# A change to a kernel

A Trainium2 kernel in raw Bass. Each change is traced through the code before it is run; then its result is given, and at the end why.

## The inputs

From the reference program:

~~~python
kernel_name = 'mk_prb_d1_jaxref_r4_eb16c9'
_drawn_inputs = setup_inputs
def setup_inputs(seed: int=0):
    np.random.seed(seed)
    _w = jnp.asarray
    def _L0_attn_setup():
        import jax, jax.numpy as jnp
        import numpy as np
        D_MODEL = 256
        STATE_DIM = 64
        BATCH = 4
        SEQ_LEN = 1024
        key = jax.random.key(seed)
        k_u, k_B, k_C = jax.random.split(key, 3)
        u = jax.random.normal(k_u, (BATCH, SEQ_LEN, D_MODEL), dtype=jnp.float32)
        log_lambda = jnp.linspace(2.94, 4.6, STATE_DIM, dtype=jnp.float32)
        B_w = jax.random.normal(k_B, (STATE_DIM, D_MODEL), dtype=jnp.float32) / np.sqrt(D_MODEL)
        C_w = jax.random.normal(k_C, (D_MODEL, STATE_DIM), dtype=jnp.float32) / np.sqrt(STATE_DIM)
        D = jnp.ones((D_MODEL,), dtype=jnp.float32)
        return {'u': u, 'log_lambda': log_lambda, 'B_w': B_w, 'C_w': C_w, 'D': D}
    _L0_attn_in = _L0_attn_setup()
    def _L0_ffn_setup():
        import jax, jax.numpy as jnp
        import numpy as np
        B, S, D, E, F = (4, 512, 256, 8, 1024)
        MIN_CAPACITY = 4
        def _make_waff():
            g = D // E
            scale = E / D
            w = np.zeros((E, D), np.float32)
            for i in range(E):
                w[i, i * g:(i + 1) * g] = scale
            return jnp.asarray(w)
        key = jax.random.key(seed)
        ks = jax.random.split(key, 6)
        inputs = jax.random.normal(ks[0], (B, S, D), dtype=jnp.float32)
        W1 = jax.random.normal(ks[1], (E, D, F), dtype=jnp.float32) * (1.0 / np.sqrt(D))
        b1 = jnp.zeros((E, F), dtype=jnp.float32)
        W2 = jax.random.normal(ks[2], (E, F, D), dtype=jnp.float32) * (1.0 / np.sqrt(F))
        b2 = jnp.zeros((E, D), dtype=jnp.float32)
        return {'inputs': inputs, 'waff': _make_waff(), 'W1': W1, 'b1': b1, 'W2': W2, 'b2': b2, 'affinity_threshold': jnp.float32(0.5)}
    _L0_ffn_in = _L0_ffn_setup()
    _d = {'L0_attn_u': _L0_attn_in['u'], 'L0_attn_log_lambda': _L0_attn_in['log_lambda'], 'L0_attn_B_w': _L0_attn_in['B_w'], 'L0_attn_C_w': _L0_attn_in['C_w'], 'L0_attn_D': _L0_attn_in['D'], 'L0_ffn_waff': _L0_ffn_in['waff'], 'L0_ffn_W1': _L0_ffn_in['W1'], 'L0_ffn_b1': _L0_ffn_in['b1'], 'L0_ffn_W2': _L0_ffn_in['W2'], 'L0_ffn_b2': _L0_ffn_in['b2'], 'L0_ffn_affinity_threshold': _L0_ffn_in['affinity_threshold']}
    _x0 = _d['L0_attn_u']
    _d['L0_attn_u'] = jax.random.normal(jax.random.fold_in(jax.random.key(seed), 1), (16, 512, 256), dtype=_x0.dtype)
    del _x0
    return _d
def setup_inputs(seed=0):
    import zlib
    import numpy as np
    out = dict(_drawn_inputs(seed))
    spreads = {'L0_attn_D': (1.0, 0.2), 'L0_ffn_b1': (0.0, 0.302), 'L0_ffn_b2': (0.0, 0.1)}
    factors = {}
    for name, (base, spread) in spreads.items():
        noise = np.random.default_rng([zlib.crc32(name.encode()), seed]).standard_normal(out[name].shape)
        drawn = base * np.exp(spread * noise) if base else spread * noise
        out[name] = jnp.asarray(drawn.astype(out[name].dtype))
    for name, factor in factors.items():
        out[name] = (out[name] * factor).astype(out[name].dtype)
    return out
~~~

## The kernel

This version passes the check below. Parts that the changes do not touch are left out, as marked.

~~~python
import concourse.bass as bass
from concourse import mybir
from contextlib import ExitStack
F32 = mybir.dt.float32
F16 = mybir.dt.float16
I32 = mybir.dt.int32
ACT = mybir.ActivationFunctionType
ALU = mybir.AluOpType
AX = mybir.AxisListType
P = 128
def moe_ssm_kernel(nc, u, log_lambda, B_w, C_w, D_w, waff, W1, b1, W2, b2, threshold, out, xn_dram, base_dram, num_dram):
    B, S, D = u.shape
# ... lines 13 to 17 left out
    TOKENS = B * S
# ... lines 19 to 22 left out
    NS = TOKENS // P + E + PAIRED - 1
    NT = NS // 2
    LEFT = 2 * (NT - MIXED)
# ... lines 26 to 28 left out
    QD = Q * D
    assert N == 64 and B * E == P and K * F == C * D and PAIRS == E and NS % 2 == 0 and NT % 2 == 0 and E - PAIRED <= 2 * MIXED
# ... lines 31 to 40 left out
    base_v = base_dram.rearrange("(b p q) d -> p b (q d)", p=P, q=Q)
    out_rows = out.rearrange("b s d -> (b s) d")
# ... lines 43 to 45 left out
    with ExitStack() as ctx:
        def sb(name, cols, dt=F32, rows=P):
            return ctx.enter_context(nc.sbuf_tensor(name, [rows, cols], dt))
# ... lines 49 to 64 left out
        c_bc = sb("c_bc", D)
# ... lines 66 to 83 left out
        inv_out = sb("inv_out", E)
# ... lines 85 to 89 left out
        idx_x = sb("idx_x", 8, I32)
        idx_b = sb("idx_b", 8, I32)
# ... lines 92 to 117 left out
        g_bc = part(work, 4 * QD, E * D)
# ... lines 119 to 132 left out
        mask_slot = part(work, o, NS)
# ... lines 134 to 136 left out
        tile_expert = part(work, o + 2 * MIXED, NT).bitcast(I32)
        o += 2 * MIXED + NT
# ... lines 139 to 143 left out
        tcmp = part(work, 3 * TE, NT * E)
# ... lines 145 to 147 left out
        junk = g_bc[:, 0:UW // 2].bitcast(F16)
        b1_all = g_bc[:, UW // 2:UW // 2 + E * P]
# ... lines 150 to 153 left out
        def raw_at(n):
            return {14: g_bc, 15: part(area, (UNITS - 1) * UW, UW)}.get(n, raw[n % 4])
# ... lines 156 to 163 left out
        HW = C * W
# ... lines 165 to 168 left out
        yr = [part(ring, 3 * HW + n * 2 * D, 2 * D) for n in range(2)]
        og = [part(ring, 3 * HW + (2 + n) * 2 * D, 2 * D) for n in range(2)]
        bg = [part(work, n * 2 * D, 2 * D) for n in range(2)]
        xg = [part(work, 2 * QD + n * 2 * D, 2 * D) for n in range(2)]
        xhi, xlo = [[part(work, 3 * QD + (2 * m + n) * D, D).bitcast(F16).rearrange("p (k t) -> p k t", k=K)
                     for n in range(2)] for m in range(2)]
        def psum(name, cols):
            return ctx.enter_context(nc.psum_tensor(name, [P, cols], F32))
        ps_t = psum("ps_t", 2 * S)
        ps_bu0 = psum("ps_bu0", S)
        ps_bu1 = psum("ps_bu1", S)
        ps_y = psum("ps_y", QD)
        ps_num = psum("ps_num", TE)
        ps_g = psum("ps_g", TE)
        ps_bu = [ps_bu0, ps_bu1]
        AFF_AT = TE - 1
        ps_h = [ps_t[:, 0:512], ps_t[:, 512:1024], ps_y[:, 0:512], ps_y[:, 512:1024]]
        CQ = C // 4
        QW = CQ * W
        ps_x = [ps_num, ps_g]
        ps_o = ps_bu
        s = {n: sem(n) for n in (
            "p_early", "p_late", "consts", "pe_const", "dve_const", "act_const", "lam_exp",
            "x_in0", "x_in1", "x_in2", "x_in3", "x_in4", "x_in5", "x_in6", "x_in7", "x_in8",
            "w_in0", "w_in1", "w_in2", "w_in3", "w_late0", "w_late1",
            "ve_ok", "std", "rstd_ok", "xn_ok", "xt_ok", "xt_out", "bu_ok", "scan_ok", "num_ok", "y_ok", "dx_ok", "base_ok",
            "xn_out0", "xn_out1", "xn_out2", "xn_out3", "xn_out4", "xn_out5", "xn_out6", "xn_out7",
            "base_out0", "base_out1", "base_out2", "base_out3", "base_out4", "base_out5", "base_out6", "base_out7",
            "wsum_ok", "bound_ok", "wscale_ok", "whi_ok", "wlo_ok", "g_pe", "g_out", "c_ok", "b1_ok",
            "low_ok", "dve_chain", "r_pool", "bmax_ok", "bmax_out", "bmax_in", "bmax_used", "scales_ok",
# ... lines 199 to 206 stand in the diff
        w_in = [s[f"w_in{n}"] for n in range(4)]
        base_out = [s[f"base_out{n}"] for n in range(8)]
        xn_out = [s[f"xn_out{n}"] for n in range(8)]
        def wait(eng, sm, v):
            if not (isinstance(v, int) and v <= 0):
                eng.wait_ge(sm, v)
        def every_q(x, q):
            return x.rearrange("n (p q) -> n q p", q=Q)[:, q, :]
        def whole(j):
            return not isinstance(j, int) or j < NT - MIXED
        def experts_of(eng, j):
            if whole(j):
                return [eng.value_load(tile_expert[0:1, bass.ds(j, 1)], min_val=0, max_val=E - 1)]
            return [eng.value_load(half_expert[0:1, 2 * j + h - LEFT:2 * j + h - LEFT + 1], min_val=0, max_val=E - 1)
                    for h in range(2)]
        def group(qt):
# ... lines 223 to 228 stand in the diff
        HIGHS = (3, 4, 5, 6, 7, 8, 9, 11, 12, 13, 14, 15)
        def xn_free(eng, i):
            eng.wait_ge(xn_out[i], 16)
            eng.wait_ge(s["dx_ok"], 2 * (2 * i + 2))
            eng.wait_ge(s["xt_ok"], K * (2 * i + 2))
        def home_free(eng, n):
            if n >= EARLY:
                eng.wait_ge(s["kept_inv"], 1)
            if n % 2 == 1:
                eng.wait_ge(base_out[n // 2], 16)
            elif n < EARLY:
                xn_free(eng, n // 2)
        @block.sync
        def _(sp):
            def u_in(i):
                sp.dma_start(xu_cols(i).rearrange("p (b c) -> p b c", b=2), u_v[:, 2 * i:2 * i + 2, :]).then_inc(s[f"x_in{i + 1}"], 16)
            def raw_in(n):
                e, w = unit(n)
                if n == 14:
                    sp.wait_ge(s["wsum_ok"], EARLY)
                    sp.wait_ge(s["wscale_ok"], EARLY)
                elif n == 15:
                    sp.wait_ge(base_out[7], 16)
                elif n >= 4:
                    sp.wait_ge(s["wlo_ok"], n - 3)
# ... lines 254 to 320 left out
        def _(pool):
            g = nc.gpsimd
            link_n = [0]
            def link(ins):
                link_n[0] += 1
                ins.then_inc(s["r_pool"], 1)
                pool.wait_ge(s["r_pool"], link_n[0])
# ... lines 328 to 344 left out
            def gate(before):
                wait(pool, s["gates"], before)
                g.tensor_tensor(cnt[:, 5:6], ones[:, 0:1], ones[:, 0:1], ALU.add).then_inc(s["gates"], 1)
# ... lines 348 to 365 left out
            link(g.tensor_tensor(cap, whole, over, ALU.subtract))
# ... lines 367 to 370 left out
            for p in range(2):
                g.memset(xg[p], 0.0).then_inc(s["cleared"], 1)
            pool.wait_ge(s["low_ok"], 1)
            pool.wait_ge(s["hi_found"], 1)
            g.tensor_scalar(search[:, 4:5], search[:, 0:1], -1.0, None, ALU.mult)
            link(g.tensor_scalar(key_hi, key_hi, search[:, 0:1], 2.0 ** 17, ALU.add, ALU.mult))
            g.memset(search[:, 0:1], -(2.0 ** 15 - 0.5))
            g.tensor_tensor(key_hi, key_hi, low_half, ALU.add).then_inc(s["key_lo_ok"], 1)
            gx, gb, sc = [s["gx0"], s["gx1"]], [s["gb0"], s["gb1"]], [s["sc0"], s["sc1"]]
            pool.wait_ge(s["cleared"], 2)
            pool.wait_ge(s["idx_ok"], 1)
            bound = pool.to_reg(TOKENS - 1)
            def is_tile(j):
                return not isinstance(j, int) or 0 <= j < NT
            def rows_in(m, r, gate_no):
                wait(pool, s["f_xt"], m - 1)
                gate(gate_no)
                direct = isinstance(m, int) and m < 4
                if not direct:
                    g.tensor_copy(idx_x[:, 2 * r:2 * r + 2], idx_all[:, bass.ds(m * 2, 2)]).then_inc(s["ix"], 1)
                    pool.wait_ge(s["ix"], m - 3)
                    gate(gate_no + 1)
                for h in range(2):
                    g.indirect_dma_start(out=xg[r % 2][:, h * D:(h + 1) * D], out_offset=None, in_=xn_dram,
                                         in_offset=bass.IndirectOffsetOnAxis(
                                             ap=idx_all[:, 2 * m + h:2 * m + h + 1] if direct else
# ... lines 397 to 417 stand in the diff
                    for h in range(2):
                        g.indirect_dma_start(out=bg[rb % 2][:, h * D:(h + 1) * D], out_offset=None, in_=base_dram,
                                             in_offset=bass.IndirectOffsetOnAxis(
                                                 ap=idx_b[:, 2 * rb + h:2 * rb + h + 1], axis=0),
                                             bounds_check=bound, oob_is_err=False).then_inc(gb[rb % 2], 16)
                return gate_no
            def step(m, r, gate_no):
                if is_tile(m):
                    gate_no = rows_in(m, r, gate_no)
                return out_and_base(m - 7, m - 5, (r + 1) % 4, (r + 3) % 4, gate_no)
            gates = 0
            for m in range(5):
                gates = rows_in(m, m % 4, gates)
            for n in range(8):
                pool.wait_ge(base_out[n], 16)
            for p in range(2):
                g.memset(bg[p], 0.0).then_inc(s["cleared"], 1)
            pool.wait_ge(s["cleared"], 4)
            for m in range(5, 8):
                gates = step(m, m % 4, gates)
            with pool.Fori(2, NT // 4) as i:
                for r in range(4):
                    step(i * 4 + r, r, i * 16 + (gates - 32 + 4 * r))
# ... lines 441 to 446 stand in the diff
        def _(act):
            a = nc.scalar
            act.dma_start(st_b, B_w).then_inc(s["p_early"], 16)
            act.dma_start(st_w, waff).then_inc(s["p_early"], 16)
            act.dma_start(st_c, C_w.rearrange("(k p) n -> p k n", p=P)).then_inc(s["p_early"], 16)
            act.dma_start(lam[0:N, 0:1], log_lambda).then_inc(s["p_early"], 16)
            act.dma_start(d_bc[:, :], D_w.partition_broadcast(P)).then_inc(s["p_late"], 16)
            act.dma_start(st_b2, b2).then_inc(s["p_late"], 16)
            act.dma_start(st_b1, b1.rearrange("e (c p) -> (e c) p", p=P)).then_inc(s["p_late"], 16)
            act.dma_start(thr_bc[:, :], threshold.partition_broadcast(P)).then_inc(s["p_late"], 16)
            def deviation(i):
                cols = slice(2 * i * Q, (2 * i + 2) * Q)
                act.wait_ge(s["ve_ok"], i + 1)
                a.activation(rstd[:, cols], ve[:, cols], ACT.Sqrt).then_inc(s["std"], 1)
            def normal(b):
                act.wait_ge(s["rstd_ok"], b // 2 + 1)
                for q in range(Q):
                    t = b * Q + q
                    last = a.activation(xn_(b)[:, q * D:(q + 1) * D], xu_(b)[:, q * D:(q + 1) * D], ACT.Identity,
                                        scale=rstd[:, t:t + 1], bias=nmr[:, t:t + 1])
                last.then_inc(s["xn_ok"], 1)
            def turned(b):
                for k in range(K):
                    act.wait_ge(s["xt_ok"], K * b + k + 1)
                    wait(act, s["bu_ok"], b - 1)
# ... lines 472 to 483 left out
            def zero_rows(i):
                act.wait_ge(s["g_pe"], (7, 7, 7, 8)[i])
                act.wait_ge(s["wsum_ok"], EARLY + 2)
                a.copy(g_bc[:, 2 * i * D:(2 * i + 2) * D], zero_out(i)).then_inc(s["g_out"], 1)
# ... lines 488 to 551 left out
            def split_x(j, p):
                act.wait_ge(s["f_xt"], j + 1)
                if not (isinstance(j, int) and j < 2):
                    act.wait_ge(s["f_h"], (j - 1) * 4)
                a.activation(xhi[p].rearrange("p k t -> p (k t)"), ps_x[p][:, 0:K * W], ACT.Copy,
                             scale=XS).then_inc(s["f_xhi"], 1)
            def hidden(j, p, between=None):
                es = experts_of(act, j)
                for qt in range(4):
                    act.wait_ge(s["f_h"], j * 4 + (1 + qt))
                    if not (isinstance(j, int) and j < 1):
                        act.wait_ge(s["f_hlo"], (j - 1) * 4 + (1 + qt))
                    if whole(j):
                        e = es[0]
                        for c in range(qt * CQ, (qt + 1) * CQ):
                            ins = a.activation(h32[:, c * W:(c + 1) * W], ps_h[qt][:, c % CQ * W:(c % CQ + 1) * W], ACT.Gelu,
                                               bias=b1t[:, bass.ds(e * C + c, 1)], scale=inv_in[:, bass.ds(e, 1)])
                    else:
                        h, chunks = group(qt)
                        e = es[h]
                        for i, c in enumerate(chunks):
                            ins = a.activation(h32[:, qt * QW + i * P:qt * QW + (i + 1) * P], ps_h[qt][:, i * P:(i + 1) * P], ACT.Gelu,
                                               bias=b1t[:, bass.ds(e * C + c, 1)], scale=inv_in[:, bass.ds(e, 1)])
                    ins.then_inc(s["f_gelu"], 1)
                    if not isinstance(j, int) or j >= BOTH:
                        act.wait_ge(s["f_y"], j - 1)
                        act.wait_ge(s["f_gelu"], j * 4 + (1 + qt))
                        cs = slice(qt * QW, (qt + 1) * QW)
                        a.activation(hhi[p][:, cs], h32[:, cs], ACT.Copy, scale=h_act[:, bass.ds(e * 4 + qt, 1)]).then_inc(s["f_hhi"], 1)
                    if qt == 1 and between:
                        between()
            def step(j, p):
                if isinstance(j, int) and j == 0:
                    hidden(0, 0, lambda: split_x(1, 1))
                elif isinstance(j, int) and j in (4, 5):
# ... lines 587 to 601 left out
            with act.Fori(PEEL // 2, NT // 2 - 1) as i:
# ... lines 603 to 605 left out
            step(NT - 2, 0)
            hidden(NT - 1, 1)
        @block.tensor
        def _(pe):
# ... lines 610 to 654 left out
            def bound(n, dst):
                return t.matmul(dst, wsum[:, n:n + 1].to_broadcast([P, P]), ident[:], start=True, stop=True)
            pe.wait_ge(s["dve_const"], 1)
            for b in range(B):
# ... lines 659 to 667 left out
                if b - 1 in SUMS:
# ... lines 669 to 672 left out
                    bound(n, ps_g[:, 0:P]).then_inc(s["bound_ok"], 1)
# ... lines 674 to 724 left out
            def late_bounds():
                pe.wait_ge(s["wsum_ok"], UNITS)
                for n in range(EARLY, UNITS):
                    last = bound(n, ps_g[:, (n - EARLY) * P:(n - EARLY + 1) * P])
# ... lines 729 to 735 left out
            gx = [s["gx0"], s["gx1"]]
            def rows_t(j, p, k):
                pe.wait_ge(gx[p], k * 32 + 32)
                if not (isinstance(j, int) and j < 2):
                    pe.wait_ge(s["f_xlo"], j - 1)
                for kk in range(K):
                    for h in range(2):
                        last = t.transpose(ps_x[p][:, kk * W + h * P:kk * W + (h + 1) * P],
                                           xg[p][:, h * D + kk * P:h * D + (kk + 1) * P], ident[:])
                last.then_inc(s["f_xt"], 1)
            def up_weights(j):
                return [pe.snap(e * (2 * UW)) for e in experts_of(pe, j)]
            def up(j, p, w0, between=None):
                pe.wait_ge(s["f_xlo"], j + 1)
                for qt in range(4):
                    if not (isinstance(j, int) and j < 1):
                        pe.wait_ge(s["f_gelu"], (j - 1) * 4 + (1 + qt))
# ... lines 753 to 755 left out
                    for i, c in enumerate(chunks):
                        dst = ps_h[qt][:, i * width:(i + 1) * width]
                        for k in range(K):
                            wh = area16[:, bass.ds(wx + (k * F + c * P), P)]
                            wl = area16[:, bass.ds(wx + (UW + k * F + c * P), P)]
                            t.matmul(dst, wh, xhi[p][:, k, slots], start=(k == 0), stop=False)
                            t.matmul(dst, wh, xlo[p][:, k, slots], start=False, stop=False)
                            last = t.matmul(dst, wl, xhi[p][:, k, slots], start=False, stop=(k == K - 1))
                    last.then_inc(s["f_h"], 1)
                    if qt == 1 and between:
                        between()
            def down(j, p):
                es = experts_of(pe, j)
                w0 = [pe.snap(e * (2 * UW) + HALF16) for e in es]
                if not (isinstance(j, int) and j < 2):
                    pe.wait_ge(s["f_yr"], j - 1)
                if isinstance(j, int) and j < PAIRED:
                    pe.wait_ge(s["wlo_ok"], E + j + 1)
                elif isinstance(j, int) and j < 7:
                    pe.wait_ge(s["wlo_ok"], es[0] + (E + 1))
                if isinstance(j, int) and j < 2:
                    pe.wait_ge(s["g_out"], 3 + j)
                for h in range(2):
                    for c in range(C):
                        if whole(j):
                            if h == 0 and c % CQ == 0:
                                pe.wait_ge(s["f_hlo"], j * 4 + (1 + c // CQ))
                            wx, at = w0[0], c * W + h * P
                        else:
                            if c % (C // 2) == 0:
                                pe.wait_ge(s["f_hlo"], j * 4 + (1 + h * 2 + c // (C // 2)))
                            wx, at = w0[h], h * C * P + c * P
# ... lines 788 to 798 stand in the diff
            pe.wait_ge(s["wlo_ok"], E)
            def step(j, p, k):
                first = j if isinstance(j, int) else PEEL
                if first == 3:
                    pe.wait_ge(s["f_xlo"], 4)
                    late_bounds()
                if first not in (0, 4, 5):
                    rows_t(j + 1, 1 - p, k + p)
                if first == 0:
                    pe.wait_ge(s["rows_ok"], 1)
                    pe.wait_ge(s["base_ok"], B)
                    pe.wait_ge(s["g_out"], 1)
                    def second_rows():
                        pe.wait_ge(s["g_out"], 2)
                        rows_t(1, 1, 0)
                    up(0, 0, first_weights, second_rows)
                else:
                    up(j, p, up_weights(j))
                if first == 4:
                    pe.wait_ge(s["wscale_ok"], EARLY + 1)
                    rows_t(5, 1, 2)
                    kept_rows()
                if first == 5:
                    pe.wait_ge(s["mask_ok"], 1)
                    rows_t(6, 0, 3)
# ... lines 824 to 828 left out
            def mixed(j, p):
                wu = up_weights(j)
                es = experts_of(pe, j - 1)
                wd = [pe.snap(e * (2 * UW) + HALF16) for e in es]
                q = 1 - p
                pe.wait_ge(s["f_xlo"], j + 1)
                pe.wait_ge(s["f_yr"], j - 2)
                for n in range(2 * C):
# ... lines 837 to 839 left out
                    if i == 0:
                        pe.wait_ge(s["f_gelu"], (j - 1) * 4 + (1 + qt))
                    dst = ps_h[qt][:, i * P:(i + 1) * P]
                    for k in range(K):
                        wh = area16[:, bass.ds(wu[h] + (k * F + c * P), P)]
                        wl = area16[:, bass.ds(wu[h] + (UW + k * F + c * P), P)]
                        t.matmul(dst, wh, xhi[p][:, k, slots], start=(k == 0), stop=False)
                        t.matmul(dst, wh, xlo[p][:, k, slots], start=False, stop=False)
                        last = t.matmul(dst, wl, xhi[p][:, k, slots], start=False, stop=(k == K - 1))
                    if i == C // 2 - 1:
                        last.then_inc(s["f_h"], 1)
                    if whole(j - 1):
                        if h == 0 and c % CQ == 0:
                            pe.wait_ge(s["f_hlo"], (j - 1) * 4 + (1 + c // CQ))
                        wx, at = wd[0], c * W + h * P
                    else:
                        if c % (C // 2) == 0:
                            pe.wait_ge(s["f_hlo"], (j - 1) * 4 + (1 + qt))
                        wx, at = wd[h], h * C * P + c * P
                    wh = area16[:, bass.ds(wx + c * D, D)]
                    wl = area16[:, bass.ds(wx + (UW + c * D), D)]
                    out_h = ps_o[q][:, h * D:(h + 1) * D]
# ... lines 862 to 865 left out
                last.then_inc(s["f_y"], 1)
# ... lines 867 to 870 left out
            with pe.Fori(PEEL // 2, NT // 2 - 1) as i:
# ... lines 872 to 874 left out
            rows_t(NT - 1, 1, NT // 2 - 1)
            mixed(NT - 2, 0)
            mixed(NT - 1, 1)
            down(NT - 1, 1)
        @block.vector
        def _(dve):
            v = nc.vector
            link_n = [0]
            def link(ins):
                link_n[0] += 1
                ins.then_inc(s["dve_chain"], 1)
                dve.wait_ge(s["dve_chain"], link_n[0])
            def power_of_two(dst, src, n, exps):
# ... lines 888 to 890 left out
                link(v.tensor_scalar(dst.bitcast(I32), exps, 23, None, ALU.logical_shift_left))
# ... lines 892 to 938 left out
            def low_part(n, src):
# ... lines 940 to 942 left out
                v.scalar_tensor_tensor(out=low(e, w, 0, UW), in0=src, scalar=scale_w[:, n:n + 1], in1=high(e, w, 0, UW),
                                       op0=ALU.mult, op1=ALU.subtract).then_inc(s["wlo_ok"], 1)
# ... lines 945 to 973 left out
            def setup():
                dve.wait_ge(s["pe_const"], 2)
                v.tensor_copy(c_bc[:, :], ps_g[:, 128:128 + D])
# ... lines 977 to 1009 left out
            for b in range(B):
# ... lines 1011 to 1019 left out
                if b == 13:
                    link(v.memset(cnt[:, 0:1], 0.0))
                    v.tensor_scalar(order, iota_f[:, 0:E], -1.0, float(E), ALU.mult, ALU.add)
                    v.tensor_scalar(e_less, iota_f[:, 0:E], float(E), None, ALU.subtract)
# ... lines 1024 to 1050 left out
            link(v.tensor_tensor(te(gap), te(aff), bt_(rowmax), ALU.subtract))
# ... lines 1052 to 1082 left out
            link(v.tensor_tensor(n_e, end9[:, 1:E + 1], end9[:, 0:E], ALU.subtract))
# ... lines 1084 to 1090 left out
            link(v.tensor_tensor(adj, t_incl, tiles_e, ALU.subtract))
            link(v.scalar_tensor_tensor(out=w9[:, 1:E + 1], in0=ps_bu0[:, 0:E], scalar=1.0, in1=so_far, op0=ALU.add, op1=ALU.add))
            link(v.tensor_tensor(n_e, ps_bu0[:, 0:E], w9[:, 0:E], ALU.subtract))
# ... lines 1094 to 1098 left out
            link(v.tensor_tensor(half_at, half_at, odd, ALU.subtract))
            link(v.scalar_tensor_tensor(out=way, in0=half_at, scalar=float(P), in1=ends_e, op0=ALU.mult, op1=ALU.subtract))
# ... lines 1101 to 1143 left out
            iv, none = mask_slot, part(work, 2 * TE, NS)
# ... lines 1145 to 1153 left out
            link(v.tensor_tensor(tc, iota_f[:, 0:NT].rearrange("p (j a) -> p j a", a=1).to_broadcast([P, NT, E]),
                                 t_incl.rearrange("p (a e) -> p a e", a=1).to_broadcast([P, NT, E]), ALU.is_ge))
            te_f = part(work, 2 * TE + NS, NT)
# ... lines 1157 to 1159 left out
            def mixed_halves():
# ... lines 1161 to 1163 left out
                th, eh = [part(work, 3 * TE + NT * E + n * 2 * MIXED * E, 2 * MIXED * E).rearrange("p (j e) -> p j e", e=E) for n in range(2)]
# ... lines 1165 to 1174 left out
            def kept():
# ... lines 1176 to 1186 left out
                link(v.tensor_tensor(small[:, 58:59], cap, cnt[:, 3:4], ALU.subtract))
# ... lines 1188 to 1198 left out
                link(v.tensor_copy(mtok16, both(kept_tok)))
                dve.wait_ge(s["plane_used"], 4)
                for i in range(4):
                    v.tensor_tensor(pairs(planes[i]), pairs(planes[i]), of(mtok16[:, i * TG:(i + 1) * TG, :], NS),
                                    ALU.mult).then_inc(s["slots_ok"], 1)
            def kept_mask():
                dve.wait_ge(s["kept_inv"], 1)
                dve.wait_ge(s["idx_ok"], 1)
                v.tensor_scalar(mask_slot, ps_num[:, 0:NS], 0.5, None, ALU.is_ge).then_inc(s["mask_ok"], 1)
            def tile_scales():
                ex_in = exps[:, 0:E]
                link(v.tensor_scalar(tmp_i[:, 0:E], ex_in, -1.0, 254.0 - 11.0, ALU.mult, ALU.add))
                link(v.tensor_scalar(tmp_i[:, 0:E], tmp_i[:, 0:E], 1.0, None, ALU.max))
                v.tensor_scalar(inv_in[:, :].bitcast(I32), tmp_i[:, 0:E], 23, None, ALU.logical_shift_left).then_inc(s["scales_ok"], 1)
                dve.wait_ge(s["scales_ok"], 1)
                link(v.scalar_tensor_tensor(out=small[:, 48:56], in0=inv_in[:, :], scalar=float(D) * 2.0 ** 15 * XS,
                                            in1=bmax[:, E:2 * E], op0=ALU.mult, op1=ALU.add))
                power_of_two(h_scale[:, :], small[:, 48:56], E, exp_h[:, :])
                v.tensor_copy(h_act[:, :].rearrange("p (e c) -> p e c", c=4),
                              h_scale[:, :].rearrange("p (e a) -> p e a", a=1).to_broadcast([P, E, 4])).then_inc(s["h_act_ok"], 1)
            def out_scales(e0, e1, scaled):
                dve.wait_ge(s["wscale_ok"], scaled)
                t_ = tmp_i[:, e0:e1]
                link(v.scalar_tensor_tensor(out=t_, in0=exps[:, E + e0:E + e1], scalar=-1.0, in1=exp_h[:, e0:e1],
                                            op0=ALU.mult, op1=ALU.subtract))
# ... lines 1224 to 1230 stand in the diff
                v.scalar_tensor_tensor(out=xlo[p].rearrange("p k t -> p (k t)"), in0=ps_x[p][:, 0:K * W], scalar=XS,
                                       in1=xhi[p].rearrange("p k t -> p (k t)"), op0=ALU.mult,
                                       op1=ALU.subtract).then_inc(s["f_xlo"], 1)
            def h_parts(j, p):
                es = experts_of(dve, j)
                for qt in range(4):
                    e = es[0] if whole(j) else es[group(qt)[0]]
                    cs = slice(qt * QW, (qt + 1) * QW)
                    dve.wait_ge(s["f_gelu"], j * 4 + (1 + qt))
                    if qt == 0 and not (isinstance(j, int) and j < 2):
                        dve.wait_ge(s["f_y"], j - 1)
                    if isinstance(j, int) and j < BOTH:
                        v.tensor_scalar(hhi[p][:, cs], h32[:, cs], h_scale[:, bass.ds(e, 1)], None,
                                        ALU.mult).then_inc(s["f_hfirst"], 1)
                        dve.wait_ge(s["f_hfirst"], j * 4 + (1 + qt))
                    else:
                        dve.wait_ge(s["f_hhi"], (j - BOTH) * 4 + (1 + qt))
                    v.scalar_tensor_tensor(out=hlo[p][:, cs], in0=h32[:, cs], scalar=h_scale[:, bass.ds(e, 1)],
                                           in1=hhi[p][:, cs], op0=ALU.mult, op1=ALU.subtract).then_inc(s["f_hlo"], 1)
            halves = [slice(h * D, (h + 1) * D) for h in range(2)]
            def drained(j, p):
                es = experts_of(dve, j)
                dve.wait_ge(s["f_y"], j + 1)
                if not (isinstance(j, int) and j < 2):
                    dve.wait_ge(s["f_o"], j - 1)
                for h, hs_ in enumerate(halves):
                    e = es[0] if whole(j) else es[h]
                    last = v.scalar_tensor_tensor(out=yr[p][:, hs_], in0=ps_o[p][:, hs_], scalar=inv_out[:, bass.ds(e, 1)],
                                                  in1=g_bc[:, bass.ds(e * D, D)], op0=ALU.mult, op1=ALU.subtract)
# ... lines 1260 to 1269 stand in the diff
                if not (isinstance(k, int) and k == 0):
                    dve.wait_ge(sc[p], k * 32)
                v.tensor_tensor(og[p].rearrange("p (h d) -> p h d", h=2), yr[p].rearrange("p (h d) -> p h d", h=2),
                                c_bc[:, :].rearrange("p (a d) -> p a d", a=1).to_broadcast([P, 2, D]),
                                ALU.add).then_inc(s["f_o"], 1)
            def step(j, p, k):
                x_low(j + 1, 1 - p)
                h_parts(j, p)
                for n in late_units(j):
                    low_part(n, late_at(n))
                result(j - 3, 1 - p, k - 2 + p)
                drained(j - 1, 1 - p)
            def zero_sum():
                dve.wait_ge(s["g_out"], PAIRS // 2)
                t_ = part(work, 2 * TE, 4 * D)
                link(v.tensor_tensor(t_, g_bc[:, 0:4 * D], g_bc[:, 4 * D:8 * D], ALU.add))
                link(v.tensor_tensor(t_[:, 0:2 * D], t_[:, 0:2 * D], t_[:, 2 * D:4 * D], ALU.add))
                link(v.tensor_tensor(t_[:, 0:D], t_[:, 0:D], t_[:, D:2 * D], ALU.add))
                v.tensor_tensor(c_bc[:, :], c_bc[:, :], t_[:, 0:D], ALU.add).then_inc(s["c_ok"], 1)
                dve.wait_ge(s["c_ok"], 1)
            tile_scales()
            largest(14)
            x_low(0, 0)
            largest(13)
            low_part(10, raw[2])
# ... lines 1295 to 1301 left out
            link(v.memset(inv_out[:, E // 2:E], 1.0))
            out_scales(0, E // 2, EARLY)
            drained(0, 0)
# ... lines 1305 to 1307 left out
            drained(1, 1)
            late_scales()
            zero_sum()
            x_low(4, 0)
            kept()
            h_parts(3, 1)
            dve.wait_ge(s["f_yr"], 2)
            out_scales(E // 2, E, EARLY + 1)
            kept_places()
            x_low(5, 1)
            h_parts(4, 0)
            kept_mask()
            dve.wait_ge(s["mask_ok"], 1)
            result(0, 0, 0)
            drained(2, 0)
            low_part(EARLY, late_at(EARLY))
            result(1, 1, 0)
            drained(3, 1)
            for j in range(5, PEEL):
                step(j, j % 2, j // 2)
            mixed_halves()
            with dve.Fori(PEEL // 2, NT // 2 - 1) as i:
                for p in range(2):
                    step(i * 2 + p, p, i)
            dve.wait_ge(s["halves_ok"], 1)
            step(NT - 2, 0, NT // 2 - 1)
            h_parts(NT - 1, 1)
# ... lines 1335 to 1343 stand in the diff
    import numpy as _np
    import concourse.bacc as _bacc
    from concourse.bass_utils import run_bass_kernel_spmd as _run
    nc = _bacc.Bacc("TRN2", target_bir_lowering=False, num_devices=1)
    arrays, args = {}, []
    for name in _INS:
        a = _np.ascontiguousarray(inputs[name])
        if a.ndim == 0:
            a = a.reshape(1)
        arrays[name] = a
        args.append(nc.dram_tensor(name, a.shape, F32, kind="ExternalInput").ap())
    shape = inputs["L0_attn_u"].shape
    out = nc.dram_tensor("out", shape, F32, kind="ExternalOutput").ap()
    rows = [shape[0] * shape[1], shape[2]]
    xn = nc.dram_tensor("xn_rows", rows, F32).ap()
    base = nc.dram_tensor("base_rows", rows, F32).ap()
    num = nc.dram_tensor("router_rows", [shape[0] * inputs["L0_ffn_waff"].shape[0], shape[1]], F32).ap()
    moe_ssm_kernel(nc, *args, out, xn, base, num)
    r = _run(nc, [arrays], core_ids=[0])
    return r.results[0]["out"]
~~~

## The check

Each version is built for the chip and then run in the instruction-level simulator with its race detector on. The run must end, and the outputs must be finite and agree with the reference within bounds. A version can fail by a data race, a semaphore race, a deadlock, NaN or inf, wrong values, a read of memory that it has not written, or a refusal by the build. The simulator fills memory that was never written with NaN and refuses most reads of bytes that still belong to an earlier tile.

## Change 1, to the kernel above

~~~diff
--- before.py
+++ after.py
@@ -199,8 +199,8 @@
             "xnorm_ok", "xroot_ok", "gelu_ok", "aff_ok", "affsum_ok", "rows_t", "aff_t", "rows_ok", "oh_ok", "counts_ok", "exp_ok", "counts_used", "tiles_ok", "halves_ok", "sig_ok", "cap_ok", "h_act_ok",
             "search", "key_hi_ok", "hi_found", "key_lo_ok", "lo_found", "places_ok", "plane_used", "idx_ok",
             "kept_ok", "kept_t", "kept_read", "slots_ok", "kept_inv", "mask_ok",
-            "gx0", "gx1", "gb0", "gb1", "sc0", "sc1", "ix", "ib", "gates", "cleared",
-            "f_xt", "f_xhi", "f_xlo", "f_h", "f_gelu", "f_hhi", "f_hfirst", "f_hlo", "f_y", "f_yr", "f_ym", "f_o")}
+            "gx0", "gx1", "gb0", "gb1", "gl0", "gl1", "sc0", "sc1", "ix", "ib", "gates", "cleared",
+            "f_xt", "f_xhi", "f_xlo", "f_h", "f_gelu", "f_hhi", "f_hfirst", "f_hlo", "f_y", "f_yr", "f_ym", "f_o", "f_half", "f_end")}
         def zero_out(i):
             return [ps_t[:, S:S + 2 * D], ps_g[:, 0:2 * D], ps_bu0[:, 0:2 * D], ps_bu1[:, 0:2 * D]][i]
         block = ctx.enter_context(nc.Block())
@@ -223,6 +223,8 @@
             return qt // 2, range(qt % 2 * (C // 2), (qt % 2 + 1) * (C // 2))
         def late_units(j):
             return {4: (EARLY,), 5: (EARLY + 1,), 6: (EARLY + 2, EARLY + 3)}.get(j, ()) if isinstance(j, int) else ()
+        def ending(j):
+            return isinstance(j, int) and j >= NT - 2
         def unit(n):
             return n % E, n // E
         SUMS = (1, 2, 3, 4, 6, 7, 8, 9, 10, 11, 12, 14)
@@ -397,21 +399,41 @@
                                              idx_x[:, 2 * r + h:2 * r + h + 1], axis=0),
                                          bounds_check=bound, oob_is_err=False).then_inc(gx[r % 2], 16)
                 return gate_no + (1 if direct else 2)
+            def last_base(j, gate_no):
+                pool.wait_ge(s["f_xt"], j + 1)
+                gate(gate_no)
+                for h in range(2):
+                    g.indirect_dma_start(out=xg[j % 2][:, h * D:(h + 1) * D], out_offset=None, in_=base_dram,
+                                         in_offset=bass.IndirectOffsetOnAxis(
+                                             ap=idx_x[:, 2 * (j % 4) + h:2 * (j % 4) + h + 1], axis=0),
+                                         bounds_check=bound, oob_is_err=False).then_inc(s[f"gl{j % 2}"], 16)
+                return gate_no + 1
             def out_and_base(t_out, t_base, ro, rb, gate_no):
+                if isinstance(t_out, int) and t_out == NT - 1:
+                    for h in range(2):
+                        pool.wait_ge(s["f_end"], h + 1)
+                        gate(gate_no)
+                        gate_no = gate_no + 1
+                        g.indirect_dma_start(out=out_rows,
+                                             out_offset=bass.IndirectOffsetOnAxis(
+                                                 ap=(idx_x if ending(t_out) else idx_b)[:, 2 * ro + h:2 * ro + h + 1], axis=0),
+                                             in_=og[ro % 2][:, h * D:(h + 1) * D], in_offset=None,
+                                             bounds_check=bound, oob_is_err=False).then_inc(sc[ro % 2], 16)
+                    return gate_no
                 if is_tile(t_out):
                     pool.wait_ge(s["f_o"], t_out + 1)
                     gate(gate_no)
                     gate_no = gate_no + 1
-                if is_tile(t_base):
+                if is_tile(t_base) and not ending(t_base):
                     g.tensor_copy(idx_b[:, 2 * rb:2 * rb + 2], idx_all[:, bass.ds(t_base * 2, 2)]).then_inc(s["ib"], 1)
                 if is_tile(t_out):
                     for h in range(2):
                         g.indirect_dma_start(out=out_rows,
                                              out_offset=bass.IndirectOffsetOnAxis(
-                                                 ap=idx_b[:, 2 * ro + h:2 * ro + h + 1], axis=0),
+                                                 ap=(idx_x if ending(t_out) else idx_b)[:, 2 * ro + h:2 * ro + h + 1], axis=0),
                                              in_=og[ro % 2][:, h * D:(h + 1) * D], in_offset=None,
                                              bounds_check=bound, oob_is_err=False).then_inc(sc[ro % 2], 16)
-                if is_tile(t_base):
+                if is_tile(t_base) and not ending(t_base):
                     pool.wait_ge(s["ib"], t_base + 1)
                     gate(gate_no)
                     gate_no = gate_no + 1
@@ -441,6 +463,8 @@
             gates += 4 * (NT // 4 * 4 - 8)
             for m in range(NT // 4 * 4, NT + 7):
                 gates = step(m, m % 4, gates)
+                if NT <= m < NT + 2:
+                    gates = last_base(m - 2, gates)
             for p in range(2):
                 pool.wait_ge(sc[p], 32 * ((NT + 1 - p) // 2))
         @block.scalar
@@ -788,11 +812,15 @@
                         wh = area16[:, bass.ds(wx + c * D, D)]
                         wl = area16[:, bass.ds(wx + (UW + c * D), D)]
                         dst = ps_o[p][:, h * D:(h + 1) * D]
+                        if h == 1 and isinstance(j, int) and j == NT - 1:
+                            dst = ps_h[0][:, 0:D]
                         hh = hhi[p][:, at:at + P]
                         hl = hlo[p][:, at:at + P]
                         t.matmul(dst, hh, wh, start=(c == 0), stop=False)
                         t.matmul(dst, hh, wl, start=False, stop=False)
                         last = t.matmul(dst, hl, wh, start=False, stop=(c == C - 1))
+                    if h == 0 and isinstance(j, int) and j == NT - 1:
+                        last.then_inc(s["f_half"], 1)
                 last.then_inc(s["f_y"], 1)
             pe.wait_ge(s["idx_ok"], 1)
             pe.wait_ge(s["tiles_ok"], 1)
@@ -1224,7 +1252,7 @@
                 link(v.tensor_scalar(t_, t_, 381.0, None, ALU.add))
                 link(v.tensor_scalar(t_, t_, 1.0, 254.0, ALU.max, ALU.min))
                 link(v.tensor_scalar(inv_out[:, e0:e1].bitcast(I32), t_, 23, None, ALU.logical_shift_left))
-            gb = [s["gb0"], s["gb1"]]
+            gb, gl = [s["gb0"], s["gb1"]], [s["gl0"], s["gl1"]]
             sc = [s["sc0"], s["sc1"]]
             def x_low(j, p):
                 dve.wait_ge(s["f_xhi"], j + 1)
@@ -1260,10 +1288,14 @@
                 last.then_inc(s["f_yr"], 1)
             def result(j, p, k):
                 dve.wait_ge(s["f_yr"], j + 1)
-                dve.wait_ge(gb[p], k * 32 + 32)
+                if ending(j):
+                    dve.wait_ge(gl[p], 32)
+                else:
+                    dve.wait_ge(gb[p], k * 32 + 32)
+                rows = xg[p] if ending(j) else bg[p]
                 for h, hs_ in enumerate(halves):
                     last = v.scalar_tensor_tensor(out=yr[p][:, hs_], in0=yr[p][:, hs_],
-                                                  scalar=mask_slot[:, bass.ds(j * 2 + h, 1)], in1=bg[p][:, hs_],
+                                                  scalar=mask_slot[:, bass.ds(j * 2 + h, 1)], in1=rows[:, hs_],
                                                   op0=ALU.mult, op1=ALU.add)
                 last.then_inc(s["f_ym"], 1)
                 dve.wait_ge(s["f_ym"], j + 1)
@@ -1335,9 +1367,22 @@
             result(NT - 4, 0, NT // 2 - 2)
             drained(NT - 2, 0)
             result(NT - 3, 1, NT // 2 - 2)
-            drained(NT - 1, 1)
             result(NT - 2, 0, NT // 2 - 1)
-            result(NT - 1, 1, NT // 2 - 1)
+            es = experts_of(dve, NT - 1)
+            dve.wait_ge(s["f_o"], NT - 2)
+            dve.wait_ge(gl[1], 32)
+            dve.wait_ge(sc[1], (NT // 2 - 1) * 32)
+            for h, hs_ in enumerate(halves):
+                if h == 0:
+                    dve.wait_ge(s["f_half"], 1)
+                else:
+                    dve.wait_ge(s["f_y"], NT)
+                link(v.scalar_tensor_tensor(out=yr[1][:, hs_], in0=ps_o[1][:, hs_] if h == 0 else ps_h[0][:, 0:D],
+                                            scalar=inv_out[:, bass.ds(es[h], 1)],
+                                            in1=g_bc[:, bass.ds(es[h] * D, D)], op0=ALU.mult, op1=ALU.subtract))
+                link(v.scalar_tensor_tensor(out=yr[1][:, hs_], in0=yr[1][:, hs_], scalar=mask_slot[:, 2 * NT - 2 + h:2 * NT - 1 + h],
+                                            in1=xg[1][:, hs_], op0=ALU.mult, op1=ALU.add))
+                v.tensor_tensor(og[1][:, hs_], yr[1][:, hs_], c_bc[:, :], ALU.add).then_inc(s["f_end"], 1)
 _INS = ["L0_attn_u", "L0_attn_log_lambda", "L0_attn_B_w", "L0_attn_C_w", "L0_attn_D", "L0_ffn_waff",
         "L0_ffn_W1", "L0_ffn_b1", "L0_ffn_W2", "L0_ffn_b2", "L0_ffn_affinity_threshold"]
 def kernel(**inputs):
~~~

### Trace

1. The hunks, in order.
 - Semaphores: adds "gl0", "gl1", "f_half", "f_end".
 - ending(j): true for Python ints NT-2 and NT-1.
 - Pool: last_base loads base rows into xg[j % 2] through idx_x, signalling gl. out_and_base skips the bg load of the ending tiles, scatters them through idx_x, and splits tile NT-1 into two scatters on f_end. The tail calls last_base after m = NT and m = NT+1.
 - PE: down(NT-1) sends half 1 to ps_h[0][:, 0:D] and signals f_half after half 0.
 - DVE: result selects gl and xg for ending tiles. The closing drained and result of NT-1 become a per-half sequence on yr[1], og[1], with link.

2. Sizes. TOKENS = 16*512 = 8192, so NS = 64 + 8 + PAIRED - 1 = 71 + PAIRED. The assert needs NS to be a multiple of 4. PAIRED is in left-out lines; 1 gives NT = 36, 5 gives NT = 38. The assert E - PAIRED <= 2*MIXED then makes MIXED at least 4 or 2, so tile NT-1 is not whole, and experts_of returns two values. es[1] exists. NT = 38 is used below, with 36 checked where the residue matters. The semaphore list names about 120 entries, plus 4, under the 256 on the core, of which some are reserved.

3. Gate numbering. Does every gate still get the number of earlier increments? The Fori runs m = 8..35 with 4 gates per trip; it is unchanged, and t_base there ends at 30, symbolic, so ending is false. Tail: m = 36, 37 take 4 each; m = 38 takes 2 (out 31, base 33), then last_base(36) takes 1 and returns gate_no + 1. m = 39 takes 2, last_base(37) 1. m = 40 takes 2 (out 33, base 35). m = 41: out 34, t_base = 36 is ending, 1 gate. m = 42: out 35, 1 gate. m = 43: out 36, 1. m = 44: t_out = 37, two gates in the split branch, each followed by an addition. All counts match the value handed on. For NT = 36 the tail starts at m = 36 = NT, and the last_base calls still happen at m = 36 and 37.

4. Index data. Does idx_x still hold the right tile? rows_in(36) writes slot r = 0 and rows_in(37) slot 1; no rows_in follows 37. last_base reads j % 4 = 0 and 1. The scatter for 36 at m = 43 has ro = (3+1) % 4 = 0, for 37 at m = 44 ro = 1. These match. With NT = 36 the slots are 2 and 3, ro = (41%4+1)%4 = 2 and 3. The copies are ordered by wait ix >= m - 3 inside rows_in. idx_b for 36 and 37 is never written and never read, and no later wait asks for ib of those tiles.

5. Reuse of xg. Who reads xg[0] before last_base(36) overwrites it? Only the PE transposes in rows_t(36), whose last increments f_xt to 37; last_base waits f_xt >= j+1 = 37. TensorE matmuls complete in program order per the Trainium skill's TensorE page, so the last transpose covers the others. The earlier gather into xg[0] was complete, because rows_t waited gx. Tile 37 likewise waits 38. Rows with an index past the bound keep stale normalised rows, finite, and are dropped by the scatter's own bounds_check with the same index. base_dram is complete because of the base_out waits before the loop.

6. Can last_base block? last_base(37) sits before step(40), which issues base 35. It needs rows_t(37), issued after PE step(35). That step needs down(34), with f_yr >= 33 (drained(32)) and f_hlo of tile 34, reached in DVE step(34), after result(30) and drained(32) of step(33). result(30) needs base 30, issued at m = 35, and sc[0] for out 28, also m = 35. rows_t(37) needs f_xlo >= 36, from x_low(35) in DVE step(34). Nothing needs anything Pool has yet to issue, so there is no cycle. last_base(36) needs even less.

7. The end of DVE. result(34) needs base 34 (m = 39) and out 32 (m = 40, on f_o >= 33, given by result(32) in step(35)). result(35) needs gb[1] >= 19*32-32 = 576: k = 17, 17*32+32 = 576, and odd bases up to 35 number 18, 576. result(36) waits gl[0] >= 32, from two scatter-side increments of 16, and sc[0] >= 18*32 for out 34 (m = 41, f_o >= 35). Then sc[1] >= 18*32 = 576 needs out 35 at m = 42, which waits f_o >= 36, given by result(35). Tile 36's scatter waits f_o >= 37, from result(36). All are served in order.

8. Semaphore meaning. Could increments of tile 37 satisfy sc[1] >= 576 early? They are issued after f_end, which follows that wait, so no. gl[1] gets exactly 32, both DMAs wanted. f_end is raised by two DVE instructions in queue order, with links between. Final waits: 32*((39-p)//2) = 608 for both parities; 19 tiles of 32 each give 608.

9. PSUM bank ps_h[0]. Down half 1 starts a group in the bank that ACT read for tile 37's qt 0. What orders it? down at h = 0, c = 0 waits f_hlo >= 37*4+1; DVE wrote that hlo after f_gelu >= 149, which is ACT's last read of ps_h[0]. So read, gelu, hlo, PE is a chain. start=(c == 0) clears bits of a bank holding no other open group, as up for 37 is closed. The 256 fp32 columns fit one 2 KiB bank.

10. Half overlap. DVE reads ps_o[1] (ps_bu1) after f_half while PE writes ps_t's first bank. Those are distinct banks, so no collision. DVE reads ps_h[0] after f_y >= 38: mixed(37) raises 37, down(37) 38. f_half sits on the final half-0 matmul, which the other then_inc does not touch. ps_o[1]'s earlier reader, drained(35), is covered by the f_yr >= 36 wait in down.

11. DVE chain for tile 37. yr[1] was last read by result(35)'s add; f_o >= 36 covers it. The first product is linked before the second reads it, the second before the tensor_tensor. This matters because the VectorE page says its drain does not make same-engine read-after-write safe. link's Python count stays right, as the printed Fori step calls no link. Half 1 writes columns 256:512 of og[1] while the scatter reads 0:256. Operands: one PSUM tensor input, SBUF pointer scalars, same start partition; legal.

12. Arithmetic. Half h uses inv_out and g_bc at es[h], mask_slot column 2*NT-2+h, which equals j*2+h, then adds c_bc. That matches drained followed by result. Removed increments: f_yr 38, f_ym 38 and f_o 38; the printed waits ask at most f_yr 37, f_ym 37 and f_o 37 (the scatter of tile 36). None is stranded.

13. Weighing. No fault was found. The riskiest new access is the PE write to ps_h[0] in down(NT-1), closed by `pe.wait_ge(s["f_hlo"], j * 4 + (1 + h * 2 + c // (C // 2)))`. Next is the reuse of xg, closed by `pool.wait_ge(s["f_xt"], j + 1)`. The left-out lines defining PAIRED and MIXED are the remaining doubt. The forecast is that the version passes.

Verdict before the run: it passes the check (chance of passing: 90 in 100).

### Result

The version passed the check. It also gave the right result on a Trainium2 chip.

## Why change 1 passed

A near version failed with a data race:

~~~text
PsumBankConflict: PSUM bank conflict (core 0): DVE READ(ps_bu1) and the earlier PE WRITE(ps_bu1) both use PSUM bank 3, partitions 0-31, and nothing orders them: the earlier instruction is PE instruction #4413 and engine DVE is only synchronized with PE instructions through #4389.
Prior Instruction I-10369 :  PE Matmult out=[dt.float32@ps_bu1_set+256:[[512, 128], [1, 256]]] in=[dt.float16@area_set:R[PE_tmp_10359][[65536, 128], [1, 256]], dt.float16@ring_set+12160:[[16384, 128], [1, 128]]] start_tensor_calc=False stop_tensor_calc=True tile_size=(128, 128) tile_position=(0, 0)  update:S[f_y]++1
[cut]
~~~

From that version to this one (the hunks that bear on the fault; 10 others are left out):

~~~diff
--- before.py
+++ after.py
@@ -800,4 +813,6 @@
                         wl = area16[:, bass.ds(wx + (UW + c * D), D)]
                         dst = ps_o[p][:, h * D:(h + 1) * D]
+                        if h == 1 and isinstance(j, int) and j == NT - 1:
+                            dst = ps_h[0][:, 0:D]
                         hh = hhi[p][:, at:at + P]
                         hl = hlo[p][:, at:at + P]
@@ -1359,8 +1378,9 @@
                 else:
                     dve.wait_ge(s["f_y"], NT)
-                link(v.scalar_tensor_tensor(out=yr[1][:, hs_], in0=ps_o[1][:, hs_], scalar=inv_out[:, bass.ds(es[h], 1)],
+                link(v.scalar_tensor_tensor(out=yr[1][:, hs_], in0=ps_o[1][:, hs_] if h == 0 else ps_h[0][:, 0:D],
+                                            scalar=inv_out[:, bass.ds(es[h], 1)],
                                             in1=g_bc[:, bass.ds(es[h] * D, D)], op0=ALU.mult, op1=ALU.subtract))
                 link(v.scalar_tensor_tensor(out=yr[1][:, hs_], in0=yr[1][:, hs_], scalar=mask_slot[:, 2 * NT - 2 + h:2 * NT - 1 + h],
-                                            in1=bg[1][:, hs_], op0=ALU.mult, op1=ALU.add))
+                                            in1=xg[1][:, hs_], op0=ALU.mult, op1=ALU.add))
                 v.tensor_tensor(og[1][:, hs_], yr[1][:, hs_], c_bc[:, :], ALU.add).then_inc(s["f_end"], 1)
 _INS = ["L0_attn_u", "L0_attn_log_lambda", "L0_attn_B_w", "L0_attn_C_w", "L0_attn_D", "L0_ffn_waff",
~~~

The riskiest place is the last tile, where DVE drains half 0 while PE still computes half 1. DVE starts after `dve.wait_ge(s["f_half"], 1)`, which orders it only behind the half-0 matmuls. A half-1 write to `ps_o[1]` would share `ps_bu1`, one 512-column bank, with that read.

The line that keeps it right is `dst = ps_h[0][:, 0:D]`, matched on DVE by `ps_o[1][:, hs_] if h == 0 else ps_h[0][:, 0:D]`. PE then writes bank 0 and DVE reads bank 3.

The near version lacks both. Its message names the DVE read of `ps_bu1` and PE #4413, writing `ps_bu1_set+256` with `update:S[f_y]++1`, the last half-1 matmul. DVE was synchronized only through #4389. The difference is 24, which is C = 8 chunks times 3 matmuls, so #4389 is the last half-0 matmul, the one carrying `f_half`. Disjoint columns do not help: the PSUM page and the message both make the unit bank and quadrant.

The new bank is free as well. With NT = 38, which the trace assumes because PAIRED is not printed, `down` first waits `f_hlo` 149, which follows `f_gelu` 149, ACT's last read of `ps_h[0]`. `f_y` 38 covers the DVE read of half 1.

The trace in hindsight. Step 10 decided it ("distinct banks, so no collision"), with step 9 closing the borrowed bank. Two slips in step 7. "out 32 (m = 40" is false: output t is issued at m = t + 7, so out 32 comes at m = 39. "two scatter-side increments of 16" is false: `gl` is raised by the two base gathers in `last_base`. Step 3 has a third slip: "4 gates per trip" is the count for one `step`, and one trip of the Fori runs four steps, so it takes 16 gates, as `i * 16` in the code says. None of the three alters the order found. Step 6 relied on the left-out body of the PE loop, and step 2 on unprinted PAIRED and MIXED. The pass settles both doubts for the simulated shapes, and the chip run also gave the right result.

To carry over. When a consumer is released after half of a PSUM tile, check that the half still being written lies in another bank, and that the borrowed bank's last reader is ordered before the new write.
